# A change to a kernel

A Trainium2 kernel in raw Bass. Each change is traced through the code before it is run; then its result is given, and at the end why.

## The inputs

The reference program's inputs, by name, type and shape:

~~~text
x: float32 [4096, 128]
adj: int32 [4096, 4096]
L0_gnn_W_gcn: float32 [127, 127]
L0_gnn_W_att: float32 [128, 128]
L0_gnn_a_att: float32 [256, 1]
L0_ffn_Wg: float32 [128, 8]
L0_ffn_bg: float32 [8]
L0_ffn_W1: float32 [8, 128, 512]
L0_ffn_b1: float32 [8, 512]
L0_ffn_W2: float32 [8, 512, 128]
L0_ffn_b2: float32 [8, 128]
~~~

## The kernel

This version passes the check below. Parts that the changes do not touch are left out, as marked.

~~~python
from contextlib import ExitStack
import numpy as np
import concourse.bass as bass
from concourse import mybir
F32 = mybir.dt.float32
F32R = mybir.dt.float32r
BF16 = mybir.dt.bfloat16
I32 = mybir.dt.int32
U32 = mybir.dt.uint32
ALU = mybir.AluOpType
ACT = mybir.ActivationFunctionType
AX_X = mybir.AxisListType.X
P = 128
N = 4096
D = 128
NT = N // P
GB = 4
NB = NT // GB
DC = D - 1
G = D + 1
E = 8
H = 512
HK = H // P
HB = H + HK
# ... lines 25 to 30 stand in the diff
ALONE = 1e30
THETA_MIN = float(np.float32(1.0 + 1e-7))
# ... lines 33 to 41 left out
PW = HALF * P
NP = 2 * GB
QW = GB * P
RAWS = 6
PIECES = NB * NP
FIRST = 6
XR = 3
# ... lines 49 to 55 left out
class Steps:
    def __init__(self, eng, sem, start=0):
        self.eng, self.sem, self.base, self.n = eng, sem, start, 0
    def value(self):
        return self.base + self.n
    def did(self, ins):
        ins.then_inc(self.sem, 1)
        self.n += 1
    def settle(self):
        self.eng.wait_ge(self.sem, self.base + self.n)
    def step(self, ins):
        self.did(ins)
        self.settle()
def gnn_moe_kernel(nc, x_rows, xT_in, adjT, wg_in, wgT_in, wa_in, waT_in, a2_in, gate_in, bg_in, w1_in, b1_in, w2_in, b2_in, out):
    disp = nc.dram_tensor("disp", [E * REGION + SPARE * P, ROW], F32).ap()
    unit = nc.dram_tensor("unit", [P, 2 * NT * P], I32).ap()
    planes = nc.dram_tensor("planes", [TOP * N + (E + SPARE) * P, D], F32).ap()
    with ExitStack() as ctx:
        def sb(name, shape, dt=F32):
            return ctx.enter_context(nc.sbuf_tensor(name, shape, dt))
        def sem(name):
            return ctx.enter_context(nc.semaphore(name))
        RAW, MASK = 0, RAWS * PW * 4
        GS = MASK + NP * PW * mybir.dt.size(PART)
        SCR = GS + PARTS * NT * D * mybir.dt.size(PART)
# ... lines 81 to 83 left out
        def at(name, shape, dt, offset):
            return nc.alloc_sbuf_tensor_at(name, shape, dt, offset=base + offset)
# ... lines 86 to 91 left out
        xrow = at("xrow", [P, XR, GB, TOP, ROW], F32, SCR)
        te = at("te", [P, 2, GB, D], F32, SCR + 12480)
        w1b = at("w1b", [P, E, HB], F32, RAW)
        w2 = at("w2", [P, E * H], F32, RAW + E * HB * 4)[:]
        w1bf = w1b[:].rearrange("p e h -> p (e h)")
        xs = at("xs", [P, 8, ROW], F32, MASK)[:]
        xsT = at("xsT", [P, 4, P], F32, MASK + 4160)[:]
        w1c = at("w1c", [P, 4, HB], F32, MASK + 6208)[:]
# ... lines 100 to 111 stand in the diff
        ex_row = at("ex_row", [P, N], F32, MASK)[:]
        grp = at("grp", [P, 5, P], F32, MASK + 16384)
        onesf, part_max, diag, row_max, h_sum = (grp[:, i, :] for i in range(5))
        gres = at("gres", [P, NT, D], F32, MASK + 32768)[:]
        unitz = at("unitz", [P, NT * P], I32, RAW)[:]
        unitd = at("unitd", [P, P], I32, RAW + 16384)[:]
        b1t = sb("b1t", [P, E * HK])
# ... lines 119 to 125 left out
        ident = sb("ident", [P, P])
        ones = sb("ones", [2, P])
        center = sb("center", [P, P])
        ltri = sb("ltri", [P, P], BF16)
        onesb = sb("onesb", [P, P], BF16)
# ... lines 131 to 133 left out
        region0 = sb("region0", [P, E])
        tokid = sb("tokid", [P, NT])
        ia = sb("ia", [P, SLOTS], I32)
        slotno = sb("slotno", [P, SLOTS])
# ... lines 138 to 147 left out
        junk = vec[:].rearrange("p a t -> p (a t)").bitcast(BF16)[:, 0:2 * GB * D].rearrange("p (a k d) -> p a k d", a=2, d=D)
        bn = sb("bn", [P, NT, 6])
        vt = sb("vt", [P, 3, NT])
        bv = sb("bv", [P, 29, GB])
# ... lines 152 to 159 left out
        both = sb("both", [P, GB * E], BF16)
        run = sb("run", [P, E])
        rowid = sb("rowid", [P, GB, E])
        pick = sb("pick", [P, TOP * GB, E])
        slotf = sb("slotf", [P, TOP * GB])
        slot = sb("slot", [P, XR, TOP * GB], U32)
        mm = sb("mm", [P, 8])
        flagi = sb("flagi", [P, 1], I32)
# ... lines 168 to 176 stand in the diff
        s_small = sem("small_weights_in")
        s_x = [sem(f"x_in{c}") for c in range(4)]
        s_xT = [sem(f"xT_in{c}") for c in range(4)]
        s_adj = [sem(f"adj_in{i}") for i in range(RAWS)]
        s_gw = sem("gate_weights_in")
        s_w = sem("expert_weights_in")
# ... lines 183 to 225 left out
        s_at = sem("halves_done")
        s_ev = sem("sums_evicted")
        s_po = sem("sums_turned")
        s_e1 = sem("elu_operand")
        s_e2 = sem("elu_exp")
# ... lines 231 to 238 left out
        s_var = sem("variance")
# ... lines 240 to 244 left out
        s_bsg = sem("sigmoid_act_steps")
# ... lines 246 to 250 left out
        s_dl = sem("gate_difference")
        s_de = sem("gate_exp")
        s_m = sem("choice_ready")
        s_pr = sem("prefix_ready")
        s_sl = sem("rows_addressed")
        s_sp = sem("dispatch_begun")
        s_yp = sem("return_begun")
        s_spare = sem("spare_rows_out")
        s_sc = [sem(f"rows_dispatched{i}") for i in range(XR)]
        s_pd = sem("padding_rows_out")
        s_eb = sem("log_dve_steps")
        s_ec = sem("exp_dve_steps")
# ... lines 263 to 268 stand in the diff
        s_padz = sem("padding_rows_ready")
        s_xsw = [sem(f"slot_rows_in{i}") for i in range(8)]
        s_T = sem("slot_turned")
        s_Tc = sem("slot_turned_copied")
        s_L1 = sem("layer1")
        s_tw = sem("tile_weights_fetched")
        s_ge = sem("gelu_done")
        s_L2 = sem("layer2")
# ... lines 277 to 283 stand in the diff
        s_out = sem("out_stored")
        def masked(eng, n):
            b, q = n // NP, n % NP
            if b >= 1 and q == AQ:
# ... lines 288 to 293 stand in the diff
            def piece(n):
                b, h, k = n // NP, n % NP // GB, n % GB
# ... lines 296 to 298 left out
            sp.dma_start(wgT[0:DC, :], wgT_in).then_inc(s_small, 16)
            sp.dma_start(waq[0:DC, 0:D], wa_in).then_inc(s_small, 16)
            sp.dma_start(vraw[:, 0:DC], wg_in).then_inc(s_small, 16)
# ... lines 302 to 306 left out
            for n in range(RAWS, AHEAD):
                masked(sp, n - RAWS)
# ... lines 309 to 315 stand in the diff
                for k in range(RAWS):
                    sp.wait_ge(s_adj[k], 16 * len(range(k, AHEAD, RAWS)))
                with sp.Fori(0, NT) as t:
                    src = adjT[bass.ds(t, 1)].rearrange("a p n -> (a p) n")
# ... lines 320 to 339 left out
                    sp.dma_start(raw[:, n % RAWS, :], piece(n)).then_inc(s_adj[n % RAWS], 16)
            masked(sp, PIECES - 2)
# ... lines 342 to 374 stand in the diff
                    sp.dma_start(yplane[k][:, FCH * c:FCH * c + FCH, :], src).then_inc(s_pl[c], 16)
# ... lines 376 to 381 left out
        def _(pool):
# ... lines 383 to 410 left out
            pool.dma_start(disp[E * REGION:, :].rearrange("(e p) r -> p e r", p=P), spare).then_inc(s_spare, 16)
            def pass_wait(i, done):
                pool.tensor_tensor(out=still[:, i:i + 1], in0=nhalf[:], in1=nhalf[:], op=ALU.add).then_inc(done, 1)
            def padding_rows():
# ... lines 415 to 438 stand in the diff
            pe.wait_ge(s_small, 16 * 5)
            mmul(ps[0][0:DC, 0:1], waT[:], a2[:], start=True, stop=True).then_inc(s_pw, 1)
            pe.wait_ge(s_pwc, 1)
            mmul(ps[0][:, 0:G], wgT[0:DC, :], waq[0:DC, :], start=True, stop=True).then_inc(s_pw, 1)
            pe.wait_ge(s_pwc, 2)
            pe.wait_ge(s_cdve, 2)
            mmul(ps[0][:, 0:256], center[:], vraw[:], start=True, stop=True).then_inc(s_pw, 1)
# ... lines 446 to 455 left out
            pe.transpose(ps[4][0:2, 0:P], mm[:, 0:2], ident[:]).then_inc(s_mb, 1)
            pe.wait_ge(s_md, 1)
            mmul(ps[4][:, 128:130], ones[:], mm[0:2, 4:6], start=True, stop=True).then_inc(s_mb, 1)
# ... lines 459 to 494 left out
            def attend_first(h):
# ... lines 496 to 503 left out
                m.then_inc(s_at, 1)
            def rows_of_sums(b, par):
                pe.wait_ge(s_ev, b + 1)
                pe.wait_ge(s_ub, 3)
                pe.wait_ge(s_e2, b)
# ... lines 509 to 513 left out
            def spread_u():
                pe.wait_ge(s_ub, 1)
                mmul(ps[5][:, 128:256], ty[0:1, 0, 1, :], ones[0:1, :], start=True, stop=True).then_inc(s_hp, 1)
            def sum_h():
                pe.wait_ge(s_ub, 2)
                mmul(ps[5][:, 256:384], ty[:, 0, 0, :], vc[:, P:P + D], start=True, stop=True).then_inc(s_hp, 1)
            def turn(b):
                pe.wait_ge(s_xl, b + 1)
                for k in range(GB):
# ... lines 523 to 528 stand in the diff
                m.then_inc(s_lg, 1)
            def places(b):
# ... lines 531 to 540 stand in the diff
                par, c = b % 2, b - 1
                Q = HALF // 4
                attend(b, 0, par, 0, Q, wait_sums=b >= 2)
                rows_of_sums(c, 1 - par)
# ... lines 545 to 551 left out
                if c >= 3:
                    places(c - 3)
                if b == NB - 1:
                    turn(c - 2)
                attend(b, 1, par, 2 * Q, HALF)
            attend_first(0)
# ... lines 558 to 613 stand in the diff
                slot_step(SLOTS - 8 + j, j)
        @block.scalar
        def _(act):
            act.preload_act_table_set("natural_log_exp_and_others")
            st = Steps(act, s_as)
            def root(o, v):
                return ((o, v, ACT.Ln, dict(scale=LN_SCALE)), (o, o, ACT.Exp, dict(scale=0.5, bias=nhalf[:])))
            def functions(st, ready, n, done, *ops):
                act.wait_ge(ready, n)
                for i, (o, a, f, kw) in enumerate(ops):
# ... lines 624 to 626 left out
                    else:
                        ins.then_inc(done, 1)
            def square_features(first, last):
                for t in range(first, last):
# ... lines 631 to 633 left out
                    act.activation(sqj[:, t % 4, 0:DC], ps[t // 4][:, t % 4 * P:t % 4 * P + DC], ACT.Square,
                                   accum_out=vec[:, 19, t:t + 1]).then_inc(s_fca, 1)
# ... lines 636 to 666 left out
            with act.Else():
                act.wait_ge(s_gs, 1)
                split_g(lambda t: act.activation(gf[:, t, 1:D], x[:, t, 1:D], ACT.Identity,
                                                 scale=vec[:, 24, t:t + 1], bias=vec[:, 10, t:t + 1]))
            def evict(b, par):
                act.wait_ge(s_at, 2 * b + 2)
                act.activation(alone[0:1, :], ps[par][0:1, :], ACT.Relu, scale=-ALONE, bias=ones[0:1, 0:1])
                act.activation(oT[:, par, :], ps[par][:], ACT.Copy).then_inc(s_ev, 1)
            def copy_turned(b):
                act.wait_ge(s_tt, b + 1)
                act.activation(xlT[:], ps[4][:], ACT.Copy).then_inc(s_ttc, 1)
            def gate_exp(b):
                act.wait_ge(s_dl, b + 1)
                act.activation(bv[:, 24, :], bv[:, 23, :], ACT.Exp).then_inc(s_de, 1)
            def elu_exp(b):
                st, par = Steps(act, s_bas, BAS * b), b % 2
# ... lines 683 to 686 left out
                st.step(act.activation(ty[:, par], ta[:], ACT.Relu, scale=-1.0))
                act.activation(te[:, par], ty[:, par], ACT.Exp, scale=-1.0)
                act.activation(ta[:], ta[:], ACT.Relu).then_inc(s_e2, 1)
            def square_y(b):
                act.wait_ge(s_y1, b + 1)
# ... lines 692 to 708 stand in the diff
                    m = act.activation(xrow[:, b % XR, k, :, 0:D], x[:, GB * b + k, :].unsqueeze(1).to_broadcast([P, TOP, D]),
                                       ACT.Identity, scale=bv[:, 21, k:k + 1], bias=bv[:, 22, k:k + 1])
                m.then_inc(s_xl, 1)
            BAS = 6
            def log_roots(b):
                functions(Steps(act, s_bas, BAS * b + 5), s_r, 2 * b + 1, s_ra, *root(bv[:, 4:7, :], bv[:, 1:4, :]))
# ... lines 715 to 722 left out
            def act_mask(b):
                n = NP * b + AQ
                act.wait_ge(s_adj[n % RAWS], 16 * (n // RAWS + 1))
                act.wait_ge(s_at, 2 * b - 1)
# ... lines 727 to 730 left out
            def batch(c):
# ... lines 732 to 746 left out
                if c >= 3:
                    gate_exp(c - 3)
                log_roots(c)
                log_theta(c)
                if c + 2 < NB:
# ... lines 752 to 812 stand in the diff
                slot_step(SLOTS - 8 + j, j)
        @block.vector
        def _(v):
            st = Steps(v, s_vs)
            TT, TS, STT = v.tensor_tensor, v.tensor_scalar, v.scalar_tensor_tensor
# ... lines 818 to 822 left out
            TS(center[:], ident[:], -1.0 / D, None, ALU.add).then_inc(s_cdve, 1)
            v.wait_ge(s_pw, 1)
            v.tensor_copy(waq[0:DC, D:G], ps[0][0:DC, 0:1]).then_inc(s_pwc, 1)
            v.wait_ge(s_pw, 2)
            v.tensor_copy(vraw[:, DC:P], ps[0][:, D:G]).then_inc(s_cdve, 1)
# ... lines 828 to 1024 left out
            def divide(b):
                v.wait_ge(s_po, b + 1)
                v.wait_ge(s_e2, b)
                for i in range(2):
                    v.reciprocal(bv[:, 28, 2 * i:2 * i + 2],
                                 ps[2 + i][:, 0:2 * G].rearrange("p (k g) -> p k g", g=G)[:, :, D]).then_inc(s_e1, 1)
            def elu(b):
                par = b % 2
                v.wait_ge(s_e2, b + 1)
                STT(out=ty[:, par], in0=te[:, par], scalar=-1.0, in1=ta[:], op0=ALU.add, op1=ALU.add).then_inc(s_y1, 1)
            def log_bounds(b, st):
                v.wait_ge(s_y2, b + 1)
                st.did(TS(bv[:, 1, :], bv[:, 0, :], NORM2_MIN, None, ALU.max))
                st.step(TS(bv[:, 2, :], bv[:, 0, :], CL, None, ALU.max))
                TS(bv[:, 3, :], bv[:, 2, :], 1.0, None, ALU.add).then_inc(s_r, 1)
            def log_roots(b, st):
                v.wait_ge(s_r, 2 * b + 1)
                v.wait_ge(s_ra, 2 * b + 1)
                newton(st, bv[:, 4:7, :], bv[:, 1:4, :], bt[:, 0:3, :])
                TT(bv[:, 7, :], bv[:, 5, :], bv[:, 6, :], ALU.add).then_inc(s_r, 1)
                st.step(v.reciprocal(bv[:, 26, :], bv[:, 4, :]))
            def log_scale(b):
                v.wait_ge(s_ra, 2 * b + 2)
                TT(bv[:, 8, :], bv[:, 7, :], bv[:, 26, :], ALU.mult).then_inc(s_al2, 1)
            def exp_bound(b):
                v.wait_ge(s_sg2, b + 1)
                TS(bv[:, 10, :], bv[:, 9, :], NORM2_MIN, None, ALU.max).then_inc(s_rc, 1)
            def exp_root(b, st):
                v.wait_ge(s_rc, 2 * b + 1)
                v.wait_ge(s_rca, 2 * b + 1)
                st.step(v.reciprocal(bt[:, 3, :], bv[:, 11, :]))
                st.step(STT(out=bt[:, 3, :], in0=bv[:, 10, :], scalar=0.5, in1=bt[:, 3, :], op0=ALU.mult, op1=ALU.mult))
                STT(out=bv[:, 11, :], in0=bv[:, 11, :], scalar=0.5, in1=bt[:, 3, :], op0=ALU.mult, op1=ALU.add).then_inc(s_rc, 1)
                v.wait_ge(s_rc, 2 * b + 2)
                st.step(v.reciprocal(bv[:, 15, :], bv[:, 11, :]))
# ... lines 1060 to 1092 left out
            def choice1(b, st):
# ... lines 1094 to 1105 left out
                TT(bv[:, 23, :], top[:, :, 1], top[:, :, 0], ALU.subtract).then_inc(s_dl, 1)
            def choice2(b, st):
                par = b % XR
                st.settle()
                st.step(v.tensor_copy(idxf[:], idx[:, :, 0:TOP].rearrange("p k c -> p c k")))
                st.did(TT(onehot[:].rearrange("p c k e -> p (c k) e"), iota8[:].unsqueeze(1).to_broadcast([P, TOP * GB, E]),
                          idxf[:].rearrange("p c k -> p (c k)").unsqueeze(2).to_broadcast([P, TOP * GB, E]), ALU.is_equal))
                st.settle()
                TT(both[:].rearrange("p (k e) -> p k e", e=E), onehot[:, 0], onehot[:, 1], ALU.add).then_inc(s_m, 1)
            def gate_weights(b, st):
                par = b % XR
                v.wait_ge(s_de, b + 1)
                st.step(TS(bv[:, 23, :], bv[:, 24, :], 1.0, None, ALU.add))
# ... lines 1119 to 1130 stand in the diff
                if b >= XR:
                    v.wait_ge(s_sp, b - XR + 1)
                    v.wait_ge(s_sc[par], 16 * TOP * GB * (b // XR))
                v.tensor_copy(slot[:, par], slotf[:]).then_inc(s_sl, 1)
            EB, EC, CHO, PL = 6, 11, 17, 4
            def log_steps(b):
                return Steps(v, s_eb, EB * b)
            def exp_steps(b):
                return Steps(v, s_ec, EC * b)
            def choice_steps(b):
                return Steps(v, s_ch, CHO * b)
            def batch(b):
                c = b - 1
                lst = log_steps(c)
                if c >= 1:
                    est = exp_steps(c - 1)
# ... lines 1147 to 1182 left out
            def rows_by_dve(b):
                v.wait_ge(s_ns, b + 1)
                for k in range(GB):
                    m = TS(xrow[:, b % XR, k, :, 0:D], x[:, GB * b + k, :].unsqueeze(1).to_broadcast([P, TOP, D]),
                           bv[:, 21, k:k + 1], bv[:, 22, k:k + 1], ALU.mult, ALU.add)
                m.then_inc(s_xl, 1)
            def copy_by_dve(b):
                v.wait_ge(s_tt, b + 1)
                v.tensor_copy(xlT[:], ps[4][:]).then_inc(s_ttc, 1)
# ... lines 1192 to 1201 left out
            for b in range(1, NB):
                batch(b)
# ... lines 1204 to 1272 stand in the diff
                if not (isinstance(s, int) and s < 4):
                    v.wait_ge(s_ge, s - 3)
                TS(w1c[:, j % 4, :], w1bf[:, bass.ds(e * HB, HB)], 1.0, None, ALU.mult)
                if not (isinstance(s, int) and s < 8):
                    v.wait_ge(s_ya, s - 7)
                TS(b2c[:, j, :], b2b[:, bass.ds(e * D, D)], 1.0, None, ALU.mult).then_inc(s_tw, 1)
            def result(s, j):
# ... lines 1280 to 1293 stand in the diff
                    if j + 4 < tiles:
                        if j % 2 == 0:
# ... lines 1296 to 1303 stand in the diff
                cs = slice(FCH * c, FCH * c + FCH)
# ... lines 1305 to 1337 left out
    result = run_bass_kernel_spmd(nc, [{f"in_{k}": v for k, v in arrays.items()}], core_ids=[0])
    return result.results[0]["out"]
~~~

## The check

Each version is built for the chip and then run in the instruction-level simulator with its race detector on. The run must end, and the outputs must be finite and agree with the reference within bounds. A version can fail by a data race, a semaphore race, a deadlock, NaN or inf, wrong values, a read of memory that it has not written, or a refusal by the build. The simulator fills memory that was never written with NaN and refuses most reads of bytes that still belong to an earlier tile.

## Change 1, to the kernel above

~~~diff
--- before.py
+++ after.py
@@ -25,6 +25,10 @@
 TOP = 2
 REGION = N + P
 SLOTS = 72
+FIRST_SLOTS = 24
+YR = 8
+PX = 64
+EARLY = 8
 SPARE = SLOTS - TOP * N // P
 ROW = D + 2
 LN_EPS = 1e-5
@@ -100,12 +104,12 @@
         hT = at("hT", [P, 4, H], F32, MASK + 22592)[:]
         b2c = at("b2c", [P, 8, D], F32, MASK + 30784)[:]
         ya = at("ya", [P, 2, D], F32, MASK + 34944)[:]
-        ys = at("ys", [P, 4, D], F32, MASK + 35968)[:]
+        ys = at("ys", [P, YR, D], F32, MASK + 35968)[:]
         yplane = [at(f"yplane{k}", [P, NT, D], F32, (MASK, MASK + 38016)[k])[:] for k in range(TOP)]
-        b2b = at("b2b", [P, E * D], F32, MASK + 54400)
+        b2b = at("b2b", [P, E * D], F32, RAW + 32896)
         pad = at("pad", [P, E, ROW], F32, MASK + 58496)[:]
-        cmpb = at("cmpb", [P, SLOTS, E], F32, MASK + 62656)[:]
-        tabs = at("tabs", [P, 2, SLOTS], F32, MASK + 64960)
+        cmpb = at("cmpb", [P, SLOTS - FIRST_SLOTS, E], F32, RAW + 37568)[:]
+        tabs = at("tabs", [P, 2, SLOTS], F32, RAW + 36992)
         spare = at("spare", [P, SPARE, ROW], F32, SCR)[:]
         wide_adj = at("wide_adj", [P, NT, P], I32, RAW)[:].rearrange("p j i -> p (j i)")
         sc_row = at("sc_row", [P, N], F32, RAW + 16384)[:]
@@ -168,9 +172,11 @@
         padid = sb("padid", [P, E])
         padrow = sb("padrow", [P, E], I32)
         tabi = sb("tabi", [P, 2, SLOTS], I32)
-        cnt = sb("cnt", [P, 5, E])
+        cnt = sb("cnt", [P, 6, E])
+        used = sb("used", [P, E + 1])
+        weight = sb("weight", [P, E])
         cnti = sb("cnti", [P, 2, E], I32)
-        yid = sb("yid", [P, 4], U32)
+        yid = sb("yid", [P, YR], U32)
         carry = sb("carry", [P, 3])
         still = sb("still", [P, 4 + XR])
         ps = [ctx.enter_context(nc.psum_tensor(f"ps{i}", [P, 512], F32)) for i in range(8)]
@@ -263,6 +269,7 @@
         s_en = sem("norm_dve_steps")
         s_eln = sem("variance_dve_steps")
         s_ch = sem("choice_dve_steps")
+        s_gwh = sem("gate_weights_written")
         s_plc = sem("place_dve_steps")
         s_tab = sem("tables_ready")
         s_pad = sem("padding_addressed")
@@ -277,7 +284,7 @@
         s_ya = sem("layer2_biased")
         s_ys = sem("result_weighted")
         s_yi = sem("result_place")
-        s_yo = [sem(f"result_out{i}") for i in range(4)]
+        s_yo = [sem(f"result_out{i}") for i in range(YR)]
         s_pl = [sem(f"planes_in{c}") for c in range(NT // FCH)]
         s_fs = sem("final_steps")
         s_fin = sem("final_sum")
@@ -288,6 +295,12 @@
                 eng.wait_ge(s_mka, b)
             else:
                 eng.wait_ge(s_mask, n + 1 - max(0, b - 1) - (b >= 1 and q > AQ))
+        def early(s):
+            return isinstance(s, int) and s < EARLY
+        def turned_bank(s, j):
+            return ps[7 if early(s) or j % 2 else 2][:, 0:P]
+        def result_bank(s, j):
+            return ps[6 if early(s) or j % 2 else 3][:, 0:D]
         block = ctx.enter_context(nc.Block())
         @block.sync
         def _(sp):
@@ -309,7 +322,7 @@
                 sp.dma_start(raw[:, n % RAWS, :], piece(n)).then_inc(s_adj[n % RAWS], 16)
             sp.dma_start(gatew[:], gate_in).then_inc(s_gw, 16)
             sp.dma_start(bgb[:], bg_in.partition_broadcast(P)).then_inc(s_gw, 16)
-            sp.dma_start(b1t[:], b1_in).then_inc(s_w, 16)
+            sp.dma_start(b1t[:], b1_in).then_inc(s_gw, 16)
             sp.wait_ge(s_flag, 1)
             wide = sp.value_load(flagi[0:1, 0:1], min_val=0, max_val=1)
             with sp.If(wide > 0):
@@ -342,33 +355,39 @@
             sp.dma_start(w1b[:, :, 0:H], w1_in.rearrange("p (e h) -> p e h", e=E)).then_inc(s_w, 16)
             masked(sp, PIECES - 1)
             sp.dma_start(w2, w2_in).then_inc(s_w, 16)
+            sp.dma_start(b2b[:], b2_in.partition_broadcast(P)).then_inc(s_w, 16)
+            def load(s, j):
+                rb = sp.value_load(tabi[0:1, 0, bass.ds(s, 1)], min_val=0, max_val=E * REGION + (SPARE - 1) * P)
+                sp.dma_start(xs[:, j, :], disp[bass.ds(rb, P), :]).then_inc(s_xsw[j], 16)
+            def row_buffer_free(s):
+                sp.wait_ge(s_T, s - 7)
+                sp.wait_ge(s_ys, s - 7)
+                sp.wait_ge(s_yi, s - 7)
+            for b in range(GB):
+                sp.wait_ge(s_sc[b % XR], 16 * TOP * GB * (b // XR + 1))
+            sp.wait_ge(s_spare, 16)
+            sp.wait_ge(s_tab, 1)
             sp.wait_ge(s_at, 2 * NB)
-            sp.dma_start(b2b[:], b2_in.partition_broadcast(P)).then_inc(s_w, 16)
+            for s in range(FIRST_SLOTS):
+                if s >= 8:
+                    row_buffer_free(s)
+                load(s, s % 8)
             sp.wait_ge(s_padz, 1)
             sp.wait_ge(s_pad, 1)
             for e in range(E):
                 last = sp.value_load(padrow[0:1, e:e + 1], min_val=0, max_val=E * REGION - P)
                 sp.dma_start(disp[bass.ds(last, P), :], pad[:, e, :]).then_inc(s_pd, 16)
-            sp.wait_ge(s_spare, 16)
-            sp.wait_ge(s_tab, 1)
+            sp.wait_ge(s_tab, 2)
             for i in range(XR):
                 sp.wait_ge(s_sc[i], 16 * TOP * GB * len(range(i, NB, XR)))
             sp.wait_ge(s_pd, 16 * E)
-            def load(s, j):
-                rb = sp.value_load(tabi[0:1, 0, bass.ds(s, 1)], min_val=0, max_val=E * REGION + (SPARE - 1) * P)
-                sp.dma_start(xs[:, j, :], disp[bass.ds(rb, P), :]).then_inc(s_xsw[j], 16)
-            sp.wait_ge(s_at, 2 * NB)
-            for s in range(8):
-                load(s, s)
-            with sp.Fori(1, SLOTS // 8) as o:
+            with sp.Fori(FIRST_SLOTS // 8, SLOTS // 8) as o:
                 for j in range(8):
                     s = 8 * o + j
-                    sp.wait_ge(s_T, s - 7)
-                    sp.wait_ge(s_ys, s - 7)
-                    sp.wait_ge(s_yi, s - 7)
+                    row_buffer_free(s)
                     load(s, j)
-            for j in range(4):
-                sp.wait_ge(s_yo[j], 16 * (SLOTS // 4))
+            for j in range(YR):
+                sp.wait_ge(s_yo[j], 16 * (SLOTS // YR))
             for c in range(NT // FCH):
                 for k in range(TOP):
                     src = planes[k * N:(k + 1) * N, :].rearrange("(p t) d -> p t d", t=NT)[:, FCH * c:FCH * c + FCH, :]
@@ -415,24 +434,37 @@
                 pool.wait_ge(s_at, 2 * NB)
                 st.step(pool.memset(pad, 0.0))
                 pool.tensor_copy(pad[:, :, D + 1], padid[:]).then_inc(s_padz, 1)
-            for b in range(NB):
-                if b == NB - 3:
-                    padding_rows()
+            def dispatch(b):
                 pool.wait_ge(s_sl, b + 1)
+                if b >= NB - 3:
+                    pool.wait_ge(s_gwh, 2 * (b - (NB - 3)) + 2)
                 pass_wait(4 + b % XR, s_sp)
                 for c in range(TOP):
                     for k in range(GB):
                         i = c * GB + k
                         pool.indirect_dma_start(disp, bass.IndirectOffsetOnAxis(slot[:, b % XR, i:i + 1], axis=0),
                                                 xrow[:, b % XR, k, c, :], None).then_inc(s_sc[b % XR], 16)
-            with pool.Fori(0, SLOTS // 4) as o:
-                for j in range(4):
-                    s = 4 * o + j
-                    pool.wait_ge(s_ys, s + 1)
-                    pool.wait_ge(s_yi, s + 1)
-                    pass_wait(j, s_yp)
-                    pool.indirect_dma_start(planes, bass.IndirectOffsetOnAxis(yid[:, j:j + 1], axis=0),
-                                            ys[:, j, :], None).then_inc(s_yo[j], 16)
+            def results_out(s, j):
+                pool.wait_ge(s_ys, s + 1)
+                pool.wait_ge(s_yi, s + 1)
+                pass_wait(j % 4, s_yp)
+                pool.indirect_dma_start(planes, bass.IndirectOffsetOnAxis(yid[:, j:j + 1], axis=0),
+                                        ys[:, j, :], None).then_inc(s_yo[j], 16)
+            for b in range(NB - 3):
+                dispatch(b)
+            padding_rows()
+            dispatch(NB - 3)
+            for s in range(4):
+                results_out(s, s)
+            dispatch(NB - 2)
+            for s in range(4, 10):
+                results_out(s, s % YR)
+            dispatch(NB - 1)
+            for s in range(10, FIRST_SLOTS):
+                results_out(s, s % YR)
+            with pool.Fori(FIRST_SLOTS // YR, SLOTS // YR) as o:
+                for j in range(YR):
+                    results_out(YR * o + j, j)
         @block.tensor
         def _(pe):
             mmul = pe.matmul
@@ -523,6 +555,8 @@
                     m = pe.transpose(ps[4][:, k * P:(k + 1) * P], xrow[:, b % XR, k, 0, 0:D], ident[:])
                 m.then_inc(s_tt, 1)
             def gate(b):
+                if b >= 1:
+                    pe.wait_ge(s_sl, b)
                 pe.wait_ge(s_ttc, b + 1)
                 for k in range(GB):
                     m = mmul(ps[5][:, k * E:(k + 1) * E], xlT[:, k * P:(k + 1) * P], gatew[:], start=True, stop=True)
@@ -531,10 +565,10 @@
                 pe.wait_ge(s_m, b + 1)
                 for k in range(GB):
                     for i in range(k + 1):
-                        mmul(ps[6][:, k * E:(k + 1) * E], (ltri if i == k else onesb)[:], both[:, i * E:(i + 1) * E],
+                        mmul(ps[5][:, PX + k * E:PX + (k + 1) * E], (ltri if i == k else onesb)[:], both[:, i * E:(i + 1) * E],
                              start=(i == 0), stop=(i == k))
                 for i in range(GB):
-                    m = mmul(ps[6][:, GB * E:GB * E + E], onesb[:], both[:, i * E:(i + 1) * E],
+                    m = mmul(ps[5][:, PX + GB * E:PX + GB * E + E], onesb[:], both[:, i * E:(i + 1) * E],
                              start=(i == 0), stop=(i == GB - 1))
                 m.then_inc(s_pr, 1)
             def batch(b):
@@ -558,56 +592,93 @@
             spread_u()
             attend_first(1)
             sum_h()
-            pe.wait_ge(s_gw, 32)
+            pe.wait_ge(s_gw, 48)
             for b in range(1, NB):
                 batch(b)
-            gate(NB - 4)
-            rows_of_sums(NB - 1, 1)
-            places(NB - 4)
-            for b in range(NB - 3, NB):
-                turn(b)
-                gate(b)
-                places(b)
             def turn_rows(s, j):
                 pe.wait_ge(s_xsw[j], 2 * (s - j) + 16)
-                if not (isinstance(s, int) and s < 2):
+                if early(s) and s >= 1:
+                    pe.wait_ge(s_Tc, s)
+                elif not early(s):
+                    if isinstance(s, int) and s == EARLY:
+                        pe.wait_ge(s_e2, NB)
                     pe.wait_ge(s_Tc, s - 1)
-                pe.transpose(ps[(4, 7)[j % 2]][:, 0:P], xs[:, j, 0:D], ident[:]).then_inc(s_T, 1)
+                pe.transpose(turned_bank(s, j), xs[:, j, 0:D], ident[:]).then_inc(s_T, 1)
             def layer1(s, j):
                 pe.wait_ge(s_Tc, s + 1)
                 pe.wait_ge(s_tw, s + 1)
-                if not (isinstance(s, int) and s < 4):
-                    pe.wait_ge(s_ge, s - 3)
+                if isinstance(s, int) and s < 2:
+                    pe.wait_ge(s_ev, NB)
+                else:
+                    pe.wait_ge(s_ge, s - 1)
                 for k in range(HK):
-                    m = mmul(ps[j % 4][:, k * P:(k + 1) * P], w1c[:, j % 4, k * P:(k + 1) * P], xsT[:, j % 4, :],
+                    m = mmul(ps[j % 2][:, k * P:(k + 1) * P], w1c[:, j % 4, k * P:(k + 1) * P], xsT[:, j % 4, :],
                              start=True, stop=True)
                 m.then_inc(s_L1, 1)
             def layer2(s, j):
                 e = pe.value_load(tabi[0:1, 1, bass.ds(s, 1)], min_val=0, max_val=E - 1)
                 pe.wait_ge(s_ge, s + 1)
-                if not (isinstance(s, int) and s < 2):
+                if early(s) and s >= 1:
+                    pe.wait_ge(s_ya, s)
+                elif not early(s):
                     pe.wait_ge(s_ya, s - 1)
                 for k in range(HK):
-                    m = mmul(ps[5 + j % 2][:, 0:D], hT[:, j % 4, k * P:(k + 1) * P],
+                    m = mmul(result_bank(s, j), hT[:, j % 4, k * P:(k + 1) * P],
                              w2[:, bass.ds(e * H + k * P, P)], start=(k == 0), stop=(k == HK - 1))
                 m.then_inc(s_L2, 1)
-            pe.wait_ge(s_w, 64)
+            l, m, n, o = NB - 1, NB - 2, NB - 3, NB - 4
+            gate(o)
+            rows_of_sums(l, 1)
+            places(o)
+            turn(n)
+            pe.wait_ge(s_w, 48)
             pe.wait_ge(s_tab, 1)
             turn_rows(0, 0)
             turn_rows(1, 1)
+            turn_rows(2, 2)
+            turn_rows(3, 3)
             layer1(0, 0)
-            turn_rows(2, 2)
             layer1(1, 1)
-            turn_rows(3, 3)
+            gate(n)
+            layer1(2, 2)
+            layer1(3, 3)
+            layer2(0, 0)
+            turn_rows(4, 4)
+            places(n)
+            layer2(1, 1)
+            layer2(2, 2)
+            layer2(3, 3)
+            turn_rows(5, 5)
+            layer1(4, 4)
+            turn_rows(6, 6)
+            layer1(5, 5)
+            turn_rows(7, 7)
+            turn(m)
+            gate(m)
+            layer1(6, 6)
+            layer1(7, 7)
+            layer2(4, 4)
+            places(m)
+            layer2(5, 5)
+            turn_rows(8, 0)
+            turn_rows(9, 1)
             def slot_step(s, j):
                 if not isinstance(s, int) or s + 2 < SLOTS:
                     layer1(s + 2, (j + 2) % 8)
                 layer2(s, j)
                 if not isinstance(s, int) or s + 4 < SLOTS:
                     turn_rows(s + 4, (j + 4) % 8)
-            for s in range(8):
-                slot_step(s, s)
-            with pe.Fori(1, SLOTS // 8 - 1) as o:
+            slot_step(6, 6)
+            turn(l)
+            slot_step(7, 7)
+            gate(l)
+            slot_step(8, 0)
+            slot_step(9, 1)
+            places(l)
+            for s in range(10, FIRST_SLOTS):
+                slot_step(s, s % 8)
+            pe.wait_ge(s_tab, 2)
+            with pe.Fori(FIRST_SLOTS // 8, SLOTS // 8 - 1) as o:
                 for j in range(8):
                     slot_step(8 * o + j, j)
             for j in range(8):
@@ -692,17 +763,26 @@
                 for k in range(GB):
                     m = act.activation(sqj[:, k, 0:DC], ty[:, b % 2, k, 1:D], ACT.Square, accum_out=bv[:, 0, k:k + 1])
                 m.then_inc(s_y2, 1)
-            def sigmoid(b):
+            def sigmoid_y(b):
                 st, par = Steps(act, s_bsg, 4 * b), b % 2
                 act.preload_act_table_set("sigmoid_and_others")
                 act.wait_ge(s_al2, b + 1)
                 for k in range(GB):
                     st.did(act.activation(te[:, par, k, :], ty[:, par, k, :], ACT.Sigmoid, scale=bv[:, 8, k:k + 1]))
-                st.settle()
+            def square_sigmoid(b):
+                act.wait_ge(s_bsg, 4 * b + 4)
                 for k in range(GB):
-                    m = act.activation(junk[:, 1, k, 0:DC], te[:, par, k, 1:D], ACT.Square, accum_out=bv[:, 9, k:k + 1])
+                    m = act.activation(junk[:, 1, k, 0:DC], te[:, b % 2, k, 1:D], ACT.Square, accum_out=bv[:, 9, k:k + 1])
                 m.then_inc(s_sg2, 1)
+            def logarithms():
                 act.preload_act_table_set("natural_log_exp_and_others")
+            def sigmoid(b):
+                sigmoid_y(b)
+                square_sigmoid(b)
+                logarithms()
+            def gate_tanh(b):
+                act.wait_ge(s_dl, b + 1)
+                act.activation(bv[:, 24, :], bv[:, 23, :], ACT.Tanh, scale=0.5).then_inc(s_de, 1)
             def normalise(b):
                 act.wait_ge(s_ns, b + 1)
                 for k in range(GB):
@@ -752,61 +832,87 @@
                     act_mask(c + 2)
             for c in range(NB - 1):
                 batch(c)
+            def gelu(s, j):
+                act.wait_ge(s_L1, s + 1)
+                if not (isinstance(s, int) and s < 4):
+                    act.wait_ge(s_L2, s - 3)
+                for k in range(HK):
+                    m = act.activation(hT[:, j % 4, k * P:(k + 1) * P], ps[j % 2][:, k * P:(k + 1) * P], ACT.Gelu,
+                                       bias=w1c[:, j % 4, H + k:H + k + 1])
+                m.then_inc(s_ge, 1)
+            def weigh(s, j):
+                act.wait_ge(s_ya, s + 1)
+                if not (isinstance(s, int) and s < YR):
+                    act.wait_ge(s_yp, s - 7)
+                    act.wait_ge(s_yo[j], 2 * (s - j))
+                act.activation(ys[:, j, :], ya[:, j % 2, :], ACT.Copy, scale=xs[:, j, D:D + 1]).then_inc(s_ys, 1)
+            def copy_rows(s, j):
+                act.wait_ge(s_T, s + 1)
+                if not (isinstance(s, int) and s < 4):
+                    act.wait_ge(s_L1, s - 3)
+                act.activation(xsT[:, j % 4, :], turned_bank(s, j), ACT.Copy).then_inc(s_Tc, 1)
             l, m, n, o = NB - 1, NB - 2, NB - 3, NB - 4
             copy_turned(o)
             evict(l, l % 2)
             deviation(n)
             gate_exp(o)
-            sigmoid(m)
+            sigmoid_y(m)
+            copy_rows(0, 0)
+            copy_rows(1, 1)
+            square_sigmoid(m)
+            copy_rows(2, 2)
+            copy_rows(3, 3)
+            act.preload_act_table(ACT.Gelu)
+            gelu(0, 0)
+            gelu(1, 1)
+            gate_tanh(n)
+            gelu(2, 2)
+            gelu(3, 3)
+            weigh(0, 0)
+            weigh(1, 1)
+            logarithms()
             elu_exp(l)
+            copy_rows(4, 4)
+            copy_rows(5, 5)
             exp_norm(m)
-            gate_exp(n)
+            weigh(2, 2)
             square_y(l)
             exp_of_norm(m)
+            weigh(3, 3)
             log_roots(l)
+            copy_rows(6, 6)
+            copy_rows(7, 7)
             log_theta(l)
-            sigmoid(l)
             deviation(m)
+            sigmoid_y(l)
+            square_sigmoid(l)
+            act.preload_act_table(ACT.Gelu)
+            gelu(4, 4)
+            gelu(5, 5)
+            gate_tanh(m)
+            gelu(6, 6)
+            gelu(7, 7)
+            logarithms()
             exp_norm(l)
             exp_of_norm(l)
-            gate_exp(m)
+            copy_rows(8, 0)
+            copy_rows(9, 1)
+            weigh(4, 4)
+            weigh(5, 5)
             deviation(l)
-            gate_exp(l)
             act.preload_act_table(ACT.Gelu)
-            def gelu(s, j):
-                act.wait_ge(s_L1, s + 1)
-                if not (isinstance(s, int) and s < 4):
-                    act.wait_ge(s_L2, s - 3)
-                for k in range(HK):
-                    m = act.activation(hT[:, j % 4, k * P:(k + 1) * P], ps[j % 4][:, k * P:(k + 1) * P], ACT.Gelu,
-                                       bias=w1c[:, j % 4, H + k:H + k + 1])
-                m.then_inc(s_ge, 1)
-            def weigh(s, j):
-                act.wait_ge(s_ya, s + 1)
-                if not (isinstance(s, int) and s < 4):
-                    act.wait_ge(s_yp, s - 3)
-                    act.wait_ge(s_yo[j % 4], 4 * (s - j % 4))
-                act.activation(ys[:, j % 4, :], ya[:, j % 2, :], ACT.Copy, scale=xs[:, j, D:D + 1]).then_inc(s_ys, 1)
-            def copy_rows(s, j):
-                act.wait_ge(s_T, s + 1)
-                if not (isinstance(s, int) and s < 4):
-                    act.wait_ge(s_L1, s - 3)
-                act.activation(xsT[:, j % 4, :], ps[(4, 7)[j % 2]][:, 0:P], ACT.Copy).then_inc(s_Tc, 1)
-            copy_rows(0, 0)
-            copy_rows(1, 1)
-            gelu(0, 0)
-            copy_rows(2, 2)
-            gelu(1, 1)
-            copy_rows(3, 3)
             def slot_step(s, j):
                 if not isinstance(s, int) or s + 2 < SLOTS:
                     gelu(s + 2, (j + 2) % 8)
                 if not isinstance(s, int) or s + 4 < SLOTS:
                     copy_rows(s + 4, (j + 4) % 8)
                 weigh(s, j)
-            for j in range(8):
-                slot_step(j, j)
-            with act.Fori(1, SLOTS // 8 - 1) as o:
+            for s in range(6, 9):
+                slot_step(s, s % 8)
+            gate_tanh(l)
+            for s in range(9, FIRST_SLOTS):
+                slot_step(s, s % 8)
+            with act.Fori(FIRST_SLOTS // 8, SLOTS // 8 - 1) as o:
                 for j in range(8):
                     slot_step(8 * o + j, j)
             for j in range(8):
@@ -1119,12 +1225,17 @@
                 st.step(v.reciprocal(bv[:, 25, :], bv[:, 23, :]))
                 st.did(v.tensor_copy(xrow[:, par, :, 0, D], bv[:, 25, :]))
                 st.did(TT(xrow[:, par, :, 1, D], bv[:, 24, :], bv[:, 25, :], ALU.mult))
+            def gate_halves(b):
+                st, par = Steps(v, s_gwh, 2 * (b - (NB - 3))), b % XR
+                v.wait_ge(s_de, b + 1)
+                st.did(TS(xrow[:, par, :, 0, D], bv[:, 24, :], -0.5, 0.5, ALU.mult, ALU.add))
+                st.did(TS(xrow[:, par, :, 1, D], bv[:, 24, :], 0.5, 0.5, ALU.mult, ALU.add))
             def place(b):
                 st, par = Steps(v, s_plc, PL * b), b % XR
                 v.wait_ge(s_pr, b + 1)
-                st.step(TT(rowid[:], ps[6][:, 0:GB * E].rearrange("p (k e) -> p k e", e=E),
+                st.step(TT(rowid[:], ps[5][:, PX:PX + GB * E].rearrange("p (k e) -> p k e", e=E),
                            run[:].unsqueeze(1).to_broadcast([P, GB, E]), ALU.add))
-                st.did(TT(run[:], run[:], ps[6][:, GB * E:GB * E + E], ALU.add))
+                st.did(TT(run[:], run[:], ps[5][:, PX + GB * E:PX + GB * E + E], ALU.add))
                 st.step(TT(pick[:].rearrange("p (c k) e -> p c (k e)", c=TOP), onehot[:].rearrange("p c k e -> p c (k e)"),
                            rowid[:].rearrange("p k e -> p (k e)").unsqueeze(1).to_broadcast([P, TOP, GB * E]), ALU.mult))
                 st.step(v.reduce_sum(slotf[:], pick[:], AX_X))
@@ -1204,69 +1315,65 @@
             l, m, n, o = NB - 1, NB - 2, NB - 3, NB - 4
             lst, mst, est = log_steps(l), exp_steps(m), exp_steps(l)
             och, nch, mch, lch = (choice_steps(b) for b in (o, n, m, l))
-            choice1(o, och)
-            choice2(o, och)
-            gate_weights(o, och)
-            place(o)
-            norm_scale(n)
-            rows_by_dve(n)
-            divide(l)
-            copy_by_dve(n)
-            exp_bound(m)
-            choice1(n, nch)
-            elu(l)
-            choice2(n, nch)
-            exp_root(m, mst)
-            log_bounds(l, lst)
-            gate_weights(n, nch)
-            place(n)
-            log_roots(l, lst)
-            log_scale(l)
-            residual(m, mst)
-            variance(m)
-            exp_bound(l)
-            norm_scale(m)
-            rows_by_dve(m)
-            exp_root(l, est)
-            copy_by_dve(m)
-            residual(l, est)
-            choice1(m, mch)
-            choice2(m, mch)
-            gate_weights(m, mch)
-            place(m)
-            variance(l)
-            norm_scale(l)
-            rows_by_dve(l)
-            copy_by_dve(l)
-            choice1(l, lch)
-            choice2(l, lch)
-            gate_weights(l, lch)
-            place(l)
-            v.wait_ge(s_sl, NB)
-            v.tensor_copy(padrow[:], run[:]).then_inc(s_pad, 1)
-            st.step(TT(cnt[:, 0, :], run[:], region0[:], ALU.subtract))
-            st.step(TS(cnt[:, 0, :], cnt[:, 0, :], float(P - 1), None, ALU.add))
-            st.step(v.tensor_copy(cnti[:, 0, :], cnt[:, 0, :]))
-            st.step(TS(cnti[:, 1, :], cnti[:, 0, :], 7, None, ALU.arith_shift_right))
-            st.step(v.tensor_copy(cnt[:, 1, :], cnti[:, 1, :]))
-            st.step(v.tensor_copy(cnt[:, 2, :], cnt[:, 1, :]))
-            for sh in (1, 2, 4):
-                a, z = (2, 3) if sh != 2 else (3, 2)
-                st.did(v.tensor_copy(cnt[:, z, 0:sh], cnt[:, a, 0:sh]))
-                st.step(TT(cnt[:, z, sh:E], cnt[:, a, sh:E], cnt[:, a, 0:E - sh], ALU.add))
-            slots = slotno[:].unsqueeze(2).to_broadcast([P, SLOTS, E])
-            st.step(TT(cmpb, cnt[:, 3, :].unsqueeze(1).to_broadcast([P, SLOTS, E]), slots, ALU.is_le))
-            st.step(v.reduce_sum(tabs[:, 0, :], cmpb, AX_X))
-            st.step(TT(cmpb, cmpb, cnt[:, 1, :].unsqueeze(1).to_broadcast([P, SLOTS, E]), ALU.mult))
-            st.step(v.reduce_sum(tabs[:, 1, :], cmpb, AX_X))
-            st.step(TT(tabs[:, 1, :], slotno[:], tabs[:, 1, :], ALU.subtract))
-            st.step(TS(tabs[:, 1, :], tabs[:, 1, :], float(P), None, ALU.mult))
-            st.step(STT(out=tabs[:, 1, :], in0=tabs[:, 0, :], scalar=float(REGION), in1=tabs[:, 1, :],
-                        op0=ALU.mult, op1=ALU.add))
-            st.step(TS(tabs[:, 0, :], tabs[:, 0, :], float(E - 1), None, ALU.min))
-            st.step(v.tensor_copy(tabi[:, 0, :], tabs[:, 1, :]))
-            v.tensor_copy(tabi[:, 1, :], tabs[:, 0, :]).then_inc(s_tab, 1)
-            v.wait_ge(s_tab, 1)
+            v.wait_ge(s_gw, 48)
+            st.step(v.tensor_copy(w1b[:, :, H:HB], b1t[:].rearrange("p (e k) -> p e k", e=E)))
+            def tiles_of(rounding):
+                st.step(TT(cnt[:, 0, :], run[:], region0[:], ALU.subtract))
+                if rounding:
+                    st.step(TS(cnt[:, 0, :], cnt[:, 0, :], float(rounding), None, ALU.add))
+                st.step(v.tensor_copy(cnti[:, 0, :], cnt[:, 0, :]))
+                st.step(TS(cnti[:, 1, :], cnti[:, 0, :], 7, None, ALU.arith_shift_right))
+                st.step(v.tensor_copy(cnt[:, 1, :], cnti[:, 1, :]))
+            def running_tiles():
+                st.step(v.tensor_copy(cnt[:, 2, :], cnt[:, 1, :]))
+                for sh in (1, 2, 4):
+                    a, z = (2, 3) if sh != 2 else (3, 2)
+                    st.did(v.tensor_copy(cnt[:, z, 0:sh], cnt[:, a, 0:sh]))
+                    st.step(TT(cnt[:, z, sh:E], cnt[:, a, sh:E], cnt[:, a, 0:E - sh], ALU.add))
+            def experts(s0, n):
+                slots = slotno[:, 0:n].unsqueeze(2).to_broadcast([P, n, E])
+                st.step(TT(cmpb[:, 0:n, :], cnt[:, 3, :].unsqueeze(1).to_broadcast([P, n, E]), slots, ALU.is_le))
+                st.step(v.reduce_sum(tabs[:, 0, s0:s0 + n], cmpb[:, 0:n, :], AX_X))
+            def tile_rows(s0, n):
+                st.step(TT(cmpb[:, 0:n, :], cmpb[:, 0:n, :], weight[:].unsqueeze(1).to_broadcast([P, n, E]), ALU.mult))
+                st.step(v.reduce_sum(tabs[:, 1, s0:s0 + n], cmpb[:, 0:n, :], AX_X))
+                st.step(TT(tabs[:, 1, s0:s0 + n], slotno[:, 0:n], tabs[:, 1, s0:s0 + n], ALU.add))
+            def table(s0, n, done):
+                st.step(TS(tabs[:, 1, s0:s0 + n], tabs[:, 1, s0:s0 + n], float(P), None, ALU.mult))
+                st.step(STT(out=tabs[:, 1, s0:s0 + n], in0=tabs[:, 0, s0:s0 + n], scalar=float(REGION), in1=tabs[:, 1, s0:s0 + n],
+                            op0=ALU.mult, op1=ALU.add))
+                st.step(TS(tabs[:, 0, s0:s0 + n], tabs[:, 0, s0:s0 + n], float(E - 1), None, ALU.min))
+                st.step(v.tensor_copy(tabi[:, 0, s0:s0 + n], tabs[:, 1, s0:s0 + n]))
+                v.tensor_copy(tabi[:, 1, s0:s0 + n], tabs[:, 0, s0:s0 + n]).then_inc(s_tab, 1)
+                v.wait_ge(s_tab, done)
+            def first_tiles():
+                tiles_of(0)
+                running_tiles()
+                st.did(TS(weight[:], cnt[:, 1, :], -1.0, None, ALU.mult))
+                st.did(TS(cnt[:, 4, :], cnt[:, 3, :], float(FIRST_SLOTS), None, ALU.min))
+                st.did(v.memset(used[:, E:E + 1], 0.0))
+                st.settle()
+                st.did(v.tensor_copy(used[:, 0:1], cnt[:, 4, 0:1]))
+                st.step(TT(used[:, 1:E], cnt[:, 4, 1:E], cnt[:, 4, 0:E - 1], ALU.subtract))
+                experts(0, FIRST_SLOTS)
+                tile_rows(0, FIRST_SLOTS)
+                table(0, FIRST_SLOTS, 1)
+            REST = SLOTS - FIRST_SLOTS
+            def other_tiles_counted():
+                v.wait_ge(s_sl, NB)
+                v.tensor_copy(padrow[:], run[:]).then_inc(s_pad, 1)
+                tiles_of(P - 1)
+                st.step(TT(cnt[:, 1, :], cnt[:, 1, :], used[:, 0:E], ALU.subtract))
+            def other_tiles_summed():
+                running_tiles()
+                st.step(TT(weight[:], used[:, 1:E + 1], used[:, 0:E], ALU.subtract))
+                st.step(TT(weight[:], weight[:], cnt[:, 1, :], ALU.subtract))
+            def other_tiles_placed():
+                experts(FIRST_SLOTS, REST)
+                tile_rows(FIRST_SLOTS, REST)
+            def other_tiles_told():
+                st.step(TS(tabs[:, 1, FIRST_SLOTS:], tabs[:, 1, FIRST_SLOTS:], used[:, 0:1], None, ALU.add))
+                table(FIRST_SLOTS, REST, 2)
             def expert_of(s):
                 return v.value_load(tabi[0:1, 1, bass.ds(s, 1)], min_val=0, max_val=E - 1)
             def fetch(s, j, e):
@@ -1280,14 +1387,86 @@
                 v.wait_ge(s_L2, s + 1)
                 if not (isinstance(s, int) and s < 2):
                     v.wait_ge(s_ys, s - 1)
-                TT(ya[:, j % 2, :], ps[5 + j % 2][:, 0:D], b2c[:, j, :], ALU.add).then_inc(s_ya, 1)
-                if not (isinstance(s, int) and s < 4):
-                    v.wait_ge(s_yo[j % 4], 4 * (s - j % 4))
-                v.tensor_copy(yid[:, j % 4:j % 4 + 1], xs[:, j, D + 1:D + 2]).then_inc(s_yi, 1)
-            v.wait_ge(s_w, 64)
-            st.step(v.tensor_copy(w1b[:, :, H:HB], b1t[:].rearrange("p (e k) -> p e k", e=E)))
-            for s in range(4):
-                fetch(s, s, expert_of(s))
+                TT(ya[:, j % 2, :], result_bank(s, j), b2c[:, j, :], ALU.add).then_inc(s_ya, 1)
+                if not (isinstance(s, int) and s < YR):
+                    v.wait_ge(s_yo[j], 2 * (s - j))
+                v.tensor_copy(yid[:, j:j + 1], xs[:, j, D + 1:D + 2]).then_inc(s_yi, 1)
+            def fetch_now(s):
+                fetch(s, s % 8, expert_of(s))
+            def slot_step(s):
+                fetch_now(s + 4)
+                result(s, s % 8)
+            first_tiles()
+            choice1(o, och)
+            choice2(o, och)
+            gate_weights(o, och)
+            place(o)
+            norm_scale(n)
+            rows_by_dve(n)
+            divide(l)
+            v.wait_ge(s_w, 48)
+            v.wait_ge(s_at, 2 * NB)
+            fetch_now(0)
+            copy_by_dve(n)
+            fetch_now(1)
+            exp_bound(m)
+            fetch_now(2)
+            fetch_now(3)
+            choice1(n, nch)
+            choice2(n, nch)
+            gate_halves(n)
+            place(n)
+            fetch_now(4)
+            fetch_now(5)
+            result(0, 0)
+            result(1, 1)
+            fetch_now(6)
+            fetch_now(7)
+            result(2, 2)
+            result(3, 3)
+            elu(l)
+            exp_root(m, mst)
+            log_bounds(l, lst)
+            residual(m, mst)
+            log_roots(l, lst)
+            variance(m)
+            log_scale(l)
+            norm_scale(m)
+            rows_by_dve(m)
+            copy_by_dve(m)
+            choice1(m, mch)
+            choice2(m, mch)
+            exp_bound(l)
+            result(4, 4)
+            gate_halves(m)
+            place(m)
+            result(5, 5)
+            fetch_now(8)
+            fetch_now(9)
+            exp_root(l, est)
+            residual(l, est)
+            variance(l)
+            norm_scale(l)
+            rows_by_dve(l)
+            slot_step(6)
+            copy_by_dve(l)
+            slot_step(7)
+            slot_step(8)
+            choice1(l, lch)
+            choice2(l, lch)
+            slot_step(9)
+            gate_halves(l)
+            place(l)
+            slot_step(10)
+            other_tiles_counted()
+            slot_step(11)
+            other_tiles_summed()
+            slot_step(12)
+            other_tiles_placed()
+            slot_step(13)
+            other_tiles_told()
+            for s in range(14, FIRST_SLOTS):
+                slot_step(s)
             def slot_steps(s0, tiles):
                 for j in range(8):
                     s = s0 + j
@@ -1296,8 +1475,7 @@
                             e = expert_of(s + 4), expert_of(s + 5)
                         fetch(s + 4, (j + 4) % 8, e[j % 2])
                     result(s, j)
-            slot_steps(0, SLOTS)
-            with v.Fori(1, SLOTS // 8 - 1) as o:
+            with v.Fori(FIRST_SLOTS // 8, SLOTS // 8 - 1) as o:
                 slot_steps(8 * o, SLOTS)
             slot_steps(SLOTS - 8, 8)
             for c in range(NT // FCH):
~~~

### Trace

1. Hunks in order.
 - Constants FIRST_SLOTS=24, YR=8, PX=64, EARLY=8.
 - `ys` and `yid` grow to 8 entries. `b2b`, `tabs` and `cmpb` move into RAW. `cnt` gets 6 rows; `used` and `weight` are new.
 - New `s_gwh`; `s_yo` has 8 entries. `turned_bank` and `result_bank` choose ps[7]/ps[2] and ps[6]/ps[3].
 - Sync: `b1t` counts on `s_gw`, `b2b` comes earlier, and 24 slots load before the padding rows.
 - Pool: dispatches 5, 6 and 7 interleave with `results_out`.
 - PE: prefix sums move to ps[5] at column 64, `gate` waits on `s_sl`, and the tail is interleaved.
 - ACT: `sigmoid` is split, `gate_tanh` is new, and the tail is interleaved.
 - DVE: `gate_halves` is new, the tables are made in two parts, and the tail is rewritten.

2. Space in RAW. `w1b` is 8*516*4 = 16512 bytes and `w2` is 16384, so both end at 32896. `b2b` runs 32896..36992, `tabs` (2*72*4 = 576) to 37568, and `cmpb` (48*8*4 = 1536) to 39104. The offsets abut and do not overlap.

3. `ys` now runs from MASK+35968 to 40064, past the start of `yplane[1]` at MASK+38016. Can a plane load overwrite a result row still being sent? Sync first waits `sp.wait_ge(s_yo[j], 16 * (SLOTS // YR))`, 144 for each of 8 buffers, which is all nine stores of each. That wait closes it.

4. Semaphore totals after the moves. `s_gw` receives three DMAs, and the printed waits are 48 on PE and DVE. `s_w` receives w1b, w2 and b2b, and the waits are 48. Any `s_gw` wait in the unprinted lines cannot be checked.

5. First table. With NB=8, the PE loop runs `places(c - 3)` for c = 3..6, so batches 0..3 are placed before the tail. `first_tiles` reads `run` at that point: 4*4*128*2 = 4096 rows, or 32 tiles. Eight remainders below 128 sum to a whole number of tiles, at most 7, so at least 25 tiles are full and 24 slots are covered. Sync waits for `s_sc` of batches `range(GB)` = 0..3, the same set. For b=3 it asks `s_sc[0]` for 256. The read rows are complete.

6. Second table. `used` holds min(running sum, 24) differenced, and `weight` is used[e+1]-used[e]-cnt[e]. Summed over the passed experts and with used[0] added, this gives used[x] minus the start of expert x. Past the last expert `used[E]` is 0, so spare tiles start at E*REGION. With at least 64 tiles in all, 40 remain among 48 slots, so the largest spare tile is 7 = SPARE-1, inside the bound of `load`.

7. Result stores. `yo[j]` is waited at 2*(s-j): for s=8, j=0 this is 16, one store; for s=16 it is 32. Right for eight buffers.

8. Dispatch of batch 5 waits `s_gwh` for 2*(5-5)+2 = 2. `gate_halves(5)` starts at base 0 and does two increments. Batches 6 and 7 give 4 and 6. These agree.

9. What did `gate_weights` increment that `gate_halves` does not? `gate_weights(b, st)` runs on the choice counter: `st.step(TS(bv[:, 23, :]...`, `st.step(v.reciprocal(bv[:, 25, :]...`, then `st.did(...)` twice. That is four increments of `s_ch`, since `choice_steps(b)` returns `Steps(v, s_ch, CHO * b)`. `gate_halves` builds its own `Steps(v, s_gwh, ...)` and adds nothing to `s_ch`.

10. The base of batch b is CHO*b = 17*b, which is not altered. `Steps.settle` waits for `self.base + self.n`, so each batch must supply exactly 17 increments for the next base to be right. PL shows the convention: `place` has step, did, step, step = 4 = PL. For CHO, `choice2` supplies 2 (one step, one did; its last TT goes to `s_m`) and `gate_weights` 4, leaving 11 for `choice1`. Its body is left out, so 11 is inferred from the constant in a passing kernel.

11. Run the tail. Batch o=4 still uses `gate_weights(o, och)`, so `s_ch` ends at 85. Batch n=5 has base 85; `choice1` and `choice2` bring it to 98, and every wait is met. `gate_halves(n)` leaves it at 98.

12. Batch m=6: `mst`'s neighbour `mch` has base 17*6 = 102. `choice1(m, mch)` can raise `s_ch` to at most 98+11 = 109 by its end, while `choice2(m, mch)` opens with `st.settle()`, which waits for 102+11 = 113. A `step` inside `choice1` would stop sooner: after the first increment it has 99 and asks for 103. Could another instruction supply the four? The printed users of `s_ch` are only these Steps, and the one later user, `lch`, is behind this wait on the same engine. The shortfall is permanent.

13. What follows. DVE stops in batch 6, so `s_m` stays at 6. PE stays in `places(m)` at `pe.wait_ge(s_m, b + 1)`, 7. Pool waits in `dispatch(6)` for `s_sl` = 7, and Sync waits in its row loads. Nothing else can raise `s_ch`.

14. PSUM, briefly. Prefix columns 64..127 share ps[5] with the gate's columns 0..31; `gate` now waits `s_sl` of the batch before, whose place steps read the prefix, and `places` waits `s_m`, which follows the DVE reading of the logits. Early slots use ps[7] and ps[6] with `s_Tc` and `s_ya` waits of s. ps[2] and ps[3] are taken from slot 8 on; PE waits `s_e2` at NB there, and `elu_exp(l)` comes after `divide(l)`'s operands. No conflict is found.

15. ACT order: `gate_tanh(n)` waits `s_dl`, which `choice1(n)` gives before the stall. The tanh form 0.5±0.5*tanh(d/2) is the two-way softmax, so the values would be right.

16. Weighing: the only fault found is the `s_ch` count, four short after batch 5, met on every schedule at batch 6. The one uncertainty is that the `choice1` increments are unprinted. The forecast is a hang.

Verdict before the run: it deadlocks (chance of passing: 10 in 100).

### Result

The version deadlocked.

~~~text
DeadlockException: Deadlock detected!
simulate(): machine quiescent with 46 timeline(s) still parked — deadlock:
  core 0 I-1348: parked on SemWait { wait: SyncWait { sync_type: semaphore, id: 193, ant_name: Some("rows_addressed"), wait_mode: sem_ge_imm, wait_value: Some(7), wait_reg: None }, receive_overhead_ns: 8 }
  core 0 I-2866: parked on SemWait { wait: SyncWait { sync_type: semaphore, id: 191, ant_name: Some("choice_ready"), wait_mode: sem_ge_imm, wait_value: Some(7), wait_reg: None }, receive_overhead_ns: 29 }
  core 0 I-5397: parked on SemWait { wait: SyncWait { sync_type: semaphore, id: 189, ant_name: Some("gate_difference"), wait_mode: sem_g
~~~

## Trying a fix

Step 12 found this fault: s_ch stops short in batch 6. "rows_addressed" 7 is Pool in dispatch(6), "choice_ready" 7 is PE in places(m); "gate_difference", whose value is cut off, is likely ACT in gate_tanh(m). The base must drop 4 per earlier gate_halves.

~~~diff
--- before.py
+++ after.py
@@ -1250,5 +1250,5 @@
                 return Steps(v, s_ec, EC * b)
             def choice_steps(b):
-                return Steps(v, s_ch, CHO * b)
+                return Steps(v, s_ch, CHO * b - 4 * max(0, b - (NB - 3)))
             def batch(b):
                 c = b - 1
~~~

Batches 0 to 5 keep their bases. Batch 6 starts at 102 - 4 = 98 and batch 7 at 119 - 8 = 111, which is 98 + 13, so each wait has its increments. No semaphore, space or order changes. The count of 11 for choice1 stays inferred, and a left-out wait on s_ch would not be corrected. The tail after batch 6 has not yet run, so a hidden race there is the main risk; its printed waits show no cycle. Chance of passing: 80 in 100.

The patched version failed with a data race.

~~~text
RaceCondition: Single-core race (core 0)
WRITE(still) without proper synchronization with prior op WRITE(still) which is Pool instruction #83, but this WRITE is only synchronized with Pool instructions through #72.
Prior Instruction I-1325 :  PL TensorTensor wait:S[result_place]>=1 out=[dt.float32@still_set:[[7, 128], [1, 1]]] in=[dt.float32@nhalf_set:[[1, 128], [1, 1]], dt.float32@nhalf_set:[[1, 128], [1, 1]]] op=AluOpType.add  update:S[return_begun]++1
Current Instruction I-1376 :  PL TensorTensor wait:S[result_place]>=5 out=[dt.float32@still_set:[[7, 128], [1, 1]]] in=[dt.float32@nhalf_set:[[1, 128], [1, 1]], dt.float32@nhalf_set:[[1, 128], [1, 1]]] op=AluOpType.add  update:S[return_begun]++1
~~~

### A second try, on top of the first

The first deadlock is gone, and a fault that it hid now shows. Pool is in results_out(4, 4), which waits for "result_place" 5; its pass_wait(j % 4, s_yp) writes column 0 of still again, after results_out(0, 0) wrote it with "result_place" 1. Before the change, weigh(4) waited for s_yp at s - 3 = 1, so Pool's s_ys wait ordered the two writes. The change made that wait s - 7, and only from s = 8, but kept j % 4, so the reuse is four apart and the proof eight apart. A repair has to order each write after the previous holder of its column. Eight columns would do too but take space; a Pool wait for s_yp at s, all earlier result passes, takes none and leaves no increment uncounted. The columns of dispatch keep their s_sp wait in place.

~~~diff
--- before.py
+++ after.py
@@ -448,4 +448,5 @@
                 pool.wait_ge(s_ys, s + 1)
                 pool.wait_ge(s_yi, s + 1)
+                pool.wait_ge(s_yp, s)
                 pass_wait(j % 4, s_yp)
                 pool.indirect_dma_start(planes, bass.IndirectOffsetOnAxis(yid[:, j:j + 1], axis=0),
~~~

Result pass s adds the increment s + 1, so the wait for s counts exactly the passes 0 to s - 1, all earlier on Pool, in the printed slots and in the loop. It cannot block and covers the column's last write at s - 4. No space or other count changes. The risk is in what has not yet run: later slots, the second table, the loops and the final planes may hide another race. Chance of passing: 69 in 100.

The patched version passed the check.

The check passed, so the count repair and the new Pool wait hold together; the patched version was not run on a chip, and the `s_yp` wait was not run alone. The base cures the deadlock. The wait orders more than its column needs: `pool.wait_ge(s_yp, s)` also covers passes s - 3 to s - 1, where a count of s - 3 covers the column's last write. That gives up the overlap of neighbouring result passes. No part of the change is undone.

## Why change 1 failed

The rule for the first fault is in the code: `settle` waits for `self.base + self.n`, so a batch must add exactly what the next base assumes. Before the change every batch ran `gate_weights`, which kept 17 true.

The second fault's rule is shown by the run: the race detector does not take Pool's program order alone as ordering two writes to the same bytes; here no chain of semaphore waits from the first write's increment reached the second. Both writes store `nhalf + nhalf`, and no printed line reads `still`, so the printed code shows no value that depends on their order; the run shows the detector's refusal, not a wrong value.

A chip would hang on the first fault as well (not run): the semaphore never reaches the value, and the Trainium skill's page on debugging hangs lists an unsatisfiable semaphore wait as a cause.

The trace in hindsight. Steps 9 to 12 decided the deadlock; the base of 102 and the 98 recount correctly. Step 14 is false in "Prefix columns 64..127": `PX + GB * E + E` is 64+32+8, so they are 64..103.

The 11 increments of `choice1` rested on left-out lines. The patched version, which subtracts 4 per later batch, ends without a hang, which agrees with them.

Step 16 reports truly that the `s_ch` count was the only fault found, but the trace missed the second one. It never tested `pass_wait(j % 4, s_yp)` against the new wait of `weigh` at `s - 7`. Step 7 checked the stores for eight buffers, but not the four columns of `still` beside them. The deadlocking run stopped before the checker could object; the first try's run reached that reuse and was refused.

To carry over. When a change replaces a helper that counts on a shared step semaphore, recount that semaphore's increments per batch against the constant that sets the next batch's base. When it deepens a ring of buffers and relaxes the waits to match, recheck everything else that was reused at the old depth under those waits.
